# A change to a kernel

A Trainium2 kernel in raw Bass. Each change is traced through the code before it is run; then its result is given, and at the end why.

## The inputs

From the reference program:

~~~python
kernel_name = 'mk_conv_seq_d1_conv_nchw256_70c581'
~~~

The reference program's inputs, by name, type and shape:

~~~text
x: float32 [8, 256, 160, 160]
L0_conv_fusion_w: float32 [256, 1024]
L0_conv_fusion_b: float32 [256]
L0_conv_bn1_g: float32 [256]
L0_conv_bn1_b: float32 [256]
L0_conv_bn1_m: float32 [256]
L0_conv_bn1_v: float32 [256]
L0_conv_sa_w: float32 [1, 2, 7, 7]
L0_conv_ca_w1: float32 [16, 256]
L0_conv_ca_w2: float32 [256, 16]
L0_conv_proj_w: float32 [1024, 256]
L0_conv_proj_b: float32 [1024]
L0_conv_bn2_g: float32 [1024]
L0_conv_bn2_b: float32 [1024]
L0_conv_bn2_m: float32 [1024]
L0_conv_bn2_v: float32 [1024]
~~~

## The kernel

This version passes the check below.

~~~python
from contextlib import ExitStack
import concourse.bass as bass
from concourse import mybir
F32 = mybir.dt.float32
F32R = mybir.dt.float32r
BF16 = mybir.dt.bfloat16
ALU = mybir.AluOpType
ACT = mybir.ActivationFunctionType
AX = mybir.AxisListType
P = 128
EPS = 1e-5
ROWS = [6, 6, 6, 6, 6, 5, 5] * 2
EXTRA = 6
THIRD = 40
CPX = 800
class Slot:
    def __init__(self, k, tiles, lag, nt):
        self.k = k
        self.a = k < nt
        self.turn = 1 <= k <= nt
        self.c = lag <= k < nt + lag
        self.c_next = lag <= k + 1 < nt + lag
        self.load_next = k + 1 < nt
        self.load_second = k + 2 < nt
        self.b, self.t = divmod(k, tiles)
        self.u = k % 2
        self.kc = k - lag
        self.pc = self.kc % 2
        self.kn = self.kc + 1
        self.pn = self.kn % 2
        self.c_is_first = k == lag
        self.first_of_image = self.c and self.kc % tiles == 0
        self.next_is_first = self.c_next and self.kn % tiles == 0
        self.nb = self.b - 1
        self.phase = self.t if self.b >= 1 and self.t <= lag - tiles and self.nb < nt // tiles else None
def haar_block(nc, x, fusion_w, fusion_b, bn1_g, bn1_b, bn1_m, bn1_v, sa_w, ca_w1, ca_w2,
               proj_w, proj_b, bn2_g, bn2_b, bn2_m, bn2_v, out):
    B, C, H, W = x.shape
    H2, W2 = H // 2, W // 2
    CT = C // P
    TILES = len(ROWS)
    LAG = TILES + EXTRA
    NT = B * TILES
    RMAX = max(ROWS)
    PXM = RMAX * W2
    XPM = 4 * PXM
    NPX = H2 * W2
    RINGPX = 3 * THIRD * W2
    NCH = NPX // CPX
    HID = ca_w1.shape[0]
    OC = proj_w.shape[0]
    NB = OC // P
    KS = sa_w.shape[2]
    PAD = KS // 2
    HP = H2 + 2 * PAD
    NK = 2 * KS
    FIRST = [sum(ROWS[:t]) for t in range(TILES)]
    assert C == 2 * P and W2 == H2 <= P and sum(ROWS) == H2 == 2 * THIRD and PXM <= 512
    assert THIRD in FIRST and TILES % 2 == 0 and NPX % CPX == 0 and THIRD * W2 % CPX == 0 and NCH == 8
    x_v = x.rearrange("b (i p) h w -> b i p (h w)", p=P)
    out_v = out.rearrange("b (i p) h w -> b i p (h w)", p=P)
    sig_dram = nc.dram_tensor("sig_scratch", [1, NPX], F32, kind="Internal").ap()
    def px_of(k):
        return ROWS[k % TILES] * W2
    def ring_px(b, px, n):
        half, rest = divmod(px, THIRD * W2)
        at = (2 * b + half) % 3 * THIRD * W2 + rest
        return slice(at, at + n)
    def ring(k):
        b, t = divmod(k, TILES)
        return ring_px(b, FIRST[t] * W2, px_of(k))
    def dram(v, k, i):
        b, t = divmod(k, TILES)
        return v[b, i, :, 4 * FIRST[t] * W2:4 * (FIRST[t] + ROWS[t]) * W2]
    with ExitStack() as ctx:
        def sb(name, shape, dt=F32):
            return ctx.enter_context(nc.sbuf_tensor(name, shape, dt))
        def sem(name):
            return ctx.enter_context(nc.semaphore(name))
        fused = sb("fused", [P, CT, RINGPX])
        xin = sb("xin", [P, CT, XPM])
        x_hi = sb("x_hi", [P, CT, XPM], F32R)
        x_lo = sb("x_lo", [P, CT, XPM], F32R)
        xout = sb("xout", [P, 4, XPM])
        wf_hi = sb("wf_hi", [P, CT, 4, C], F32R)
        wf_lo = sb("wf_lo", [P, CT, 4, C], F32R)
        wp_hi = sb("wp_hi", [P, CT, OC], F32R)
        wp_lo = sb("wp_lo", [P, CT, OC], F32R)
        y_hi = sb("y_hi", [P, 2, CT, PXM], F32R)
        y_lo = sb("y_lo", [P, 2, CT, PXM], F32R)
        relu = sb("relu", [P, 2, PXM])
        sd = sb("sd", [P, 2, 2 * PXM])
        mx = sb("mx", [P, PXM])
        sm = sb("sm", [P, PXM])
        sigb = sb("sigb", [P, CPX])
        maps = sb("maps", [W2, 2, HP])
        band = sb("band", [W2, NK, W2])
        sig = sb("sig", [H2, W2])
        ident = sb("ident", [P, P])
        ones = sb("ones", [P, 2])
        squeeze = sb("squeeze", [P, CT, HID])
        excite = sb("excite", [HID, C])
        v1 = sb("v1", [P, 5, CT])
        v2 = sb("v2", [P, 5, NB])
        t1 = sb("t1", [P, 4, CT + NB])
        bias1 = t1[:, 3, 0:CT]
        bias2 = t1[:, 3, CT:CT + NB]
        nbias2 = sb("nbias2", [P, NB])
        both = sb("both", [P, 2, CT])
        part = sb("part", [P, 2, CT, NCH])
        pool = sb("pool", [P, CT, 2])
        hid = sb("hid", [HID, 2])
        logit = sb("logit", [P, CT])
        ch = sb("ch", [P, CT])
        eye_pad = relu[0:W2, 0, 0:W2 + 2 * PAD]
        taps = relu[0:W2, 1, 0:NK * KS]
        junk = relu[:, :, :].rearrange("p a b -> p (a b)").bitcast(BF16)[:, 0:CPX]
        stage = fused[:, 1, 2 * THIRD * W2:3 * THIRD * W2]
        stage2 = fused[:, 0, 2 * THIRD * W2:3 * THIRD * W2]
        fw = stage[:, 0:CT * 4 * C].rearrange("p (t q c) -> p t q c", t=CT, q=4)
        fh = xout[:, 0:3, :].rearrange("p a b -> p (a b)")[:, 0:CT * 4 * C].rearrange("p (t q c) -> p t q c", t=CT, q=4)
        pw = stage2[:, 0:NB * C].rearrange("p (t c) -> p t c", t=NB)
        tmp = xout[:, 3, 0:4 * C].rearrange("p (q c) -> p q c", q=4)
        tmp2 = stage2[:, 8 * C:12 * C].rearrange("p (q c) -> p q c", q=4)
        m1 = mx[0:HID, 0:C]
        m2 = sm[:, 0:CT * HID].rearrange("p (t h) -> p t h", t=CT)
        pp = [ctx.enter_context(nc.psum_tensor(f"pp{j}", [P, 512], F32)) for j in range(4)]
        pf = [ctx.enter_context(nc.psum_tensor(f"pf{j}", [P, 512], F32)) for j in range(2)]
        pm = ctx.enter_context(nc.psum_tensor("pm", [P, 1024], F32))
        MEANS = 896
        w_landed = sem("w_landed")
        v_landed = sem("v_landed")
        mlp_landed = sem("mlp_landed")
        taps_landed = sem("taps_landed")
        ident_ready = sem("ident_ready")
        pool_mem = sem("pool_mem")
        ones_ready = sem("ones_ready")
        var_ready = sem("var_ready")
        root_ready = sem("root_ready")
        dve_step = sem("dve_step")
        fh_ready = sem("fh_ready")
        pw_ready = sem("pw_ready")
        wf_psum = sem("wf_psum")
        wfhi_ready = sem("wfhi_ready")
        wflo_ready = sem("wflo_ready")
        wp_psum = sem("wp_psum")
        wphi_ready = sem("wphi_ready")
        wplo_ready = sem("wplo_ready")
        mlp_psum = sem("mlp_psum")
        mlp_ready = sem("mlp_ready")
        bias_ready = sem("bias_ready")
        band_pass = sem("band_pass")
        x_landed = [sem(f"x_landed{i}") for i in range(CT)]
        xhi_ready = [sem(f"xhi_ready{i}") for i in range(CT)]
        xlo_ready = [sem(f"xlo_ready{i}") for i in range(CT)]
        x_used0 = sem("x_used0")
        f_psum = sem("f_psum")
        f_ready = sem("f_ready")
        mx_ready = sem("mx_ready")
        sm_ready = sem("sm_ready")
        t_psum = sem("t_psum")
        map_ready = sem("map_ready")
        conv_psum = sem("conv_psum")
        sig_ready = sem("sig_ready")
        sig_stored = sem("sig_stored")
        sigb_landed = sem("sigb_landed")
        mult_done = sem("mult_done")
        csum_done = sem("csum_done")
        pool_ready = sem("pool_ready")
        hid_psum = sem("hid_psum")
        hid_ready = sem("hid_ready")
        logit_psum = sem("logit_psum")
        logit_ready = sem("logit_ready")
        ch_ready = sem("ch_ready")
        hi_ready = sem("hi_ready")
        lo_ready = sem("lo_ready")
        p_psum = sem("p_psum")
        r_ready = sem("r_ready")
        sd_ready = sem("sd_ready")
        cell_ready = sem("cell_ready")
        x_added = [sem(f"x_added{p}") for p in range(4)]
        stored = [sem(f"stored{p}") for p in range(4)]
        LL, LH, HL, HH = range(4)
        GATED = {1: (0, 1), 2: (2, 3), 3: (4, 5), 4: (6, 7)}
        LAST = LAG - TILES
        def need(eng, s, value):
            if value > 0:
                eng.wait_ge(s, value)
        slots = [Slot(k, TILES, LAG, NT) for k in range(NT + LAG)]
        def pairs(i, k):
            return xin[:, i, 0:4 * px_of(k)].rearrange("p (z w s) -> p s z w", w=W2, s=2)
        def halves(v, i, k):
            return v[:, i, 0:4 * px_of(k)].rearrange("p (s z w) -> p s z w", s=2, w=W2)
        block = ctx.enter_context(nc.Block())
        @block.sync
        def _(sp):
            sp.dma_start(fw, fusion_w.rearrange("(t p) (q c) -> p t q c", p=P, q=4)).then_inc(w_landed, 16)
            with nc.allow_non_contiguous_dma(reason="per-channel vectors"):
                for i, v in enumerate((fusion_b, bn1_g, bn1_b, bn1_m, bn1_v)):
                    sp.dma_start(v1[:, i, :], v.rearrange("(t p) -> p t", p=P)).then_inc(v_landed, 16)
            for i in range(CT):
                sp.dma_start(xin[:, i, 0:4 * px_of(0)], dram(x_v, 0, i)).then_inc(x_landed[i], 16)
            with nc.allow_non_contiguous_dma(reason="per-channel vectors"):
                for i, v in enumerate((proj_b, bn2_g, bn2_b, bn2_m, bn2_v)):
                    sp.dma_start(v2[:, i, :], v.rearrange("(t p) -> p t", p=P)).then_inc(v_landed, 16)
            sp.dma_start(pw, proj_w.rearrange("(t p) c -> p t c", p=P)).then_inc(w_landed, 16)
            sp.dma_start(m1, ca_w1).then_inc(mlp_landed, 16)
            with nc.allow_non_contiguous_dma(reason="short rows"):
                sp.dma_start(m2, ca_w2.rearrange("(t p) h -> p t h", p=P)).then_inc(mlp_landed, 16)
            sp.dma_start(taps, sa_w.rearrange("o m y x -> o (m y x)").to_broadcast([W2, NK * KS])
                         ).then_inc(taps_landed, 16)
            def load_x(k, i):
                sp.wait_ge(xlo_ready[i], k)
                sp.dma_start(xin[:, i, 0:4 * px_of(k)], dram(x_v, k, i)).then_inc(x_landed[i], 16)
            def store(kc, i):
                g = 2 * kc + i
                sp.wait_ge(x_added[g % 4], 16 * (g // 4 + 1))
                sp.dma_start(dram(out_v, kc, i), xout[:, g % 4, 0:4 * px_of(kc)]).then_inc(stored[g % 4], 16)
            def load_sig(s, c):
                need(sp, mult_done, CT * (NCH * s.nb + c))
                sp.dma_start(sigb[:, :], sig_dram[:, c * CPX:(c + 1) * CPX].to_broadcast([P, CPX])
                             ).then_inc(sigb_landed, 16)
            def body(s):
                if s.phase == 1:
                    need(sp, mult_done, CT * NCH * s.nb)
                    sp.wait_ge(sig_ready, s.nb + 1)
                    sp.dma_start(sig_dram.rearrange("o (h w) -> (o h) w", w=W2), sig[:, :]
                                 ).then_inc(sig_stored, 16)
                    sp.wait_ge(sig_stored, 16 * (s.nb + 1))
                if s.phase in GATED:
                    load_sig(s, GATED[s.phase][0])
                if s.load_second:
                    load_x(s.k + 2, 0)
                if s.c and not s.c_is_first:
                    store(s.kc - 1, 0)
                if s.phase in GATED:
                    load_sig(s, GATED[s.phase][1])
                if s.load_second:
                    load_x(s.k + 2, 1)
                if s.c and not s.c_is_first:
                    store(s.kc - 1, 1)
            for i in range(CT):
                load_x(1, i)
            for s in slots:
                body(s)
            for i in range(CT):
                store(NT - 1, i)
            for p in range(4):
                sp.wait_ge(stored[p], 16 * len(range(p, 2 * NT, 4)))
        @block.gpsimd
        def _(gp):
            nc.gpsimd.memset(ident[:, :], 0.0).then_inc(pool_mem, 1)
            nc.gpsimd.memset(eye_pad, 0.0).then_inc(pool_mem, 1)
            nc.gpsimd.memset(maps[:, :, :], 0.0).then_inc(ones_ready, 1)
            nc.gpsimd.memset(ones[:, :], 1.0).then_inc(ones_ready, 1)
            gp.wait_ge(pool_mem, 2)
            nc.gpsimd.affine_select(out=ident[:, :], in_=ident[:, :], compare_op=ALU.not_equal, fill=1.0,
                                    base=0, pattern=[[-1, P]], channel_multiplier=1).then_inc(ident_ready, 1)
            nc.gpsimd.affine_select(out=eye_pad, in_=eye_pad, compare_op=ALU.not_equal, fill=1.0,
                                    base=PAD, pattern=[[-1, W2 + 2 * PAD]], channel_multiplier=1
                                    ).then_inc(ident_ready, 1)
            def channel_sum(s):
                n = px_of(s.k)
                gp.wait_ge(f_ready, CT * (s.k + 1))
                gp.wait_ge(mx_ready, s.k + 1)
                need(gp, t_psum, s.k)
                nc.gpsimd.tensor_tensor(sm[:, 0:n], fused[:, 0, ring(s.k)], fused[:, 1, ring(s.k)],
                                        ALU.add).then_inc(sm_ready, 1)
            def add_x(kc, i):
                g = 2 * kc + i
                gp.wait_ge(cell_ready, 2 * (g + 1))
                nc.gpsimd.dma_start(xout[:, g % 4, 0:4 * px_of(kc)], dram(x_v, kc, i), accum_op=ALU.add
                                    ).then_inc(x_added[g % 4], 16)
            def body(s):
                if s.c:
                    add_x(s.kc, 0)
                if s.a:
                    channel_sum(s)
                if s.c:
                    add_x(s.kc, 1)
            for s in slots:
                body(s)
        @block.tensor
        def _(pe):
            pe.wait_ge(ident_ready, 1)
            pe.wait_ge(fh_ready, 8)
            for q in range(4):
                for i in range(CT):
                    for o in range(CT):
                        mm = pe.transpose(pp[q][:, (i * CT + o) * P:(i * CT + o + 1) * P],
                                          fh[:, o, q, i * P:(i + 1) * P], ident[:, :])
                mm.then_inc(wf_psum, 1)
            pe.wait_ge(pw_ready, 1)
            for q in range(4):
                bank = pf[q] if q < 2 else pm[:, (q - 2) * 512:(q - 1) * 512]
                for o in range(4):
                    mm = pe.transpose(bank[:, o * P:(o + 1) * P],
                                      pw[:, (q % 2) * 4 + o, (q // 2) * P:(q // 2 + 1) * P], ident[:, :])
                mm.then_inc(wp_psum, 1)
            pe.wait_ge(mlp_landed, 32)
            pe.wait_ge(wflo_ready, 1)
            for i in range(CT):
                pe.transpose(pp[0][:, i * HID:(i + 1) * HID], m1[:, i * P:(i + 1) * P], ident[0:HID, 0:HID])
            for i in range(CT):
                mm = pe.transpose(pp[0][0:HID, C + i * P:C + (i + 1) * P], m2[:, i, :], ident[:, :])
            mm.then_inc(mlp_psum, 1)
            pe.wait_ge(wflo_ready, 4)
            pe.wait_ge(wplo_ready, 4)
            pe.wait_ge(mlp_ready, 2)
            pe.wait_ge(ones_ready, 2)
            def project(s, i):
                g = 2 * s.kc + i
                n_px = px_of(s.kc)
                for n, j in enumerate((LH, LL, HH, HL)):
                    if j in (LH, HH):
                        need(pe, r_ready, 2 * g - 1 + n // 2)
                    else:
                        need(pe, sd_ready, 4 * g - 2 + n - 1)
                    cols = slice(j * C + i * P, j * C + (i + 1) * P)
                    for kt in range(CT):
                        for m, (w, y) in enumerate(((wp_hi, y_hi), (wp_lo, y_hi), (wp_hi, y_lo))):
                            mm = pe.matmul(pp[j][:, 0:n_px], w[:, kt, cols], y[:, s.pc, kt, 0:n_px],
                                           start=(kt == 0 and m == 0), stop=(kt == CT - 1 and m == 2))
                    mm.then_inc(p_psum, 1)
            def fusion(s, i):
                n_px = px_of(s.k)
                pe.wait_ge(xlo_ready[i], s.k + 1)
                xh, xl = (v[:, i, 0:4 * n_px].rearrange("p (s y e w) -> p s y e w", s=2, e=2, w=W2)
                          for v in (x_hi, x_lo))
                for q in range(4):
                    for o in range(CT):
                        if i == 0 and q == 0:
                            need(pe, f_ready, CT * (s.k - 1) + o + 1)
                        for m, (w, v) in enumerate(((wf_hi, xh), (wf_lo, xh), (wf_hi, xl))):
                            mm = pe.matmul(pf[o][:, 0:n_px].rearrange("p (y w) -> p y w", w=W2),
                                           w[:, i, q, o * P:(o + 1) * P], v[:, q % 2, :, q // 2, :],
                                           start=(i == 0 and q == 0 and m == 0),
                                           stop=(i == CT - 1 and q == 3 and m == 2))
                        if i == 0 and q == 3 and o == CT - 1:
                            mm.then_inc(x_used0, 1)
                        if i == CT - 1 and q == 3:
                            mm.then_inc(f_psum, 1)
            def turn(s):
                k = s.k - 1
                rows = ROWS[k % TILES]
                pe.wait_ge(mx_ready, k + 1)
                pe.wait_ge(sm_ready, k + 1)
                need(pe, map_ready, 2 * k)
                if s.phase == 1:
                    pe.wait_ge(sig_ready, s.nb + 1)
                if s.phase == LAST:
                    pe.wait_ge(logit_ready, s.nb + 1)
                for r in range(rows):
                    pe.transpose(pm[0:W2, r * P:(r + 1) * P], mx[:, r * W2:(r + 1) * W2], ident[:, :])
                for r in range(rows):
                    mm = pe.matmul(pm[0:W2, MEANS + r:MEANS + r + 1], sm[:, r * W2:(r + 1) * W2],
                                   ones[:, 0:1], start=True, stop=True)
                mm.then_inc(t_psum, 1)
            def body(s):
                if s.a:
                    fusion(s, 0)
                if s.phase == LAST:
                    pe.wait_ge(hid_ready, s.nb + 1)
                    for i in range(CT):
                        mm = pe.matmul(pm[:, 512 + 2 * i:514 + 2 * i], excite[:, i * P:(i + 1) * P], hid[:, :],
                                       start=True, stop=True)
                    mm.then_inc(logit_psum, 1)
                    if s.a:
                        fusion(s, 1)
                    if s.turn:
                        turn(s)
                if s.c:
                    pe.wait_ge(lo_ready, CT * (s.kc + 1))
                    project(s, 0)
                if s.phase != LAST:
                    if s.turn:
                        turn(s)
                    if s.a:
                        fusion(s, 1)
                if s.c:
                    project(s, 1)
                if s.phase == 0:
                    pe.wait_ge(map_ready, 2 * s.k)
                    pe.wait_ge(band_pass, KS * NK)
                    for j in range(NK):
                        mm = pe.matmul(pm[0:H2, 0:W2], maps[:, j // KS, j % KS:j % KS + H2], band[:, j, :],
                                       start=(j == 0), stop=(j == NK - 1))
                    mm.then_inc(conv_psum, 1)
                if s.phase == LAST - 1:
                    pe.wait_ge(pool_ready, 2 * (s.nb + 1))
                    if s.turn:
                        pe.wait_ge(map_ready, 2 * s.k)
                    for i in range(CT):
                        mm = pe.matmul(pm[0:HID, 0:2], squeeze[:, i, :], pool[:, i, :],
                                       start=(i == 0), stop=(i == CT - 1))
                    mm.then_inc(hid_psum, 1)
            for s in slots:
                body(s)
        @block.scalar
        def _(act):
            def x_upper(k, i):
                act.wait_ge(x_landed[i], 16 * (k + 1))
                need(act, *((x_used0, k) if i == 0 else (f_psum, CT * k)))
                nc.scalar.activation(halves(x_hi, i, k), pairs(i, k), ACT.Copy).then_inc(xhi_ready[i], 1)
            act.wait_ge(var_ready, 2)
            nc.scalar.activation(t1[:, 1, :], t1[:, 0, :], ACT.Sqrt).then_inc(root_ready, 1)
            for q in range(4):
                act.wait_ge(wf_psum, q + 1)
                nc.scalar.activation(wf_hi[:, :, q, :], pp[q][:, :].rearrange("p (i o) -> p i o", i=CT),
                                     ACT.Copy).then_inc(wfhi_ready, 1)
            for i in range(CT):
                x_upper(0, i)
            for q in range(4):
                act.wait_ge(wp_psum, q + 1)
                bank = pf[q][:, :] if q < 2 else pm[:, (q - 2) * 512:(q - 1) * 512]
                nc.scalar.activation(wp_hi[:, q // 2, (q % 2) * 512:(q % 2 + 1) * 512], bank,
                                     ACT.Copy).then_inc(wphi_ready, 1)
            act.wait_ge(mlp_psum, 1)
            nc.scalar.activation(squeeze[:, :, :].rearrange("p a b -> p (a b)"), pp[0][:, 0:CT * HID],
                                 ACT.Copy).then_inc(mlp_ready, 1)
            nc.scalar.activation(excite[:, :], pp[0][0:HID, C:2 * C], ACT.Copy).then_inc(mlp_ready, 1)
            act.wait_ge(bias_ready, 3)
            def relus(s, i):
                g = 2 * s.kc + i
                n_px = px_of(s.kc)
                if i == 1 and s.phase and s.phase - 1 in GATED:
                    act.wait_ge(csum_done, CT * (NCH * s.nb + GATED[s.phase - 1][1] + 1))
                for n, j in enumerate((LH, HH)):
                    act.wait_ge(p_psum, 4 * g + 1 + 2 * n)
                    need(act, sd_ready, 4 * g - 2 + 2 * n)
                    nc.scalar.activation(relu[:, n, 0:n_px], pp[j][:, 0:n_px], ACT.Relu,
                                         bias=bias2[:, j * CT + i:j * CT + i + 1]).then_inc(r_ready, 1)
            def chunk_means(s, c):
                act.wait_ge(mult_done, CT * (NCH * s.nb + c + 1))
                need(act, pool_ready, 2 * s.nb)
                need(act, sd_ready, 8 * s.kc + 4)
                for i in range(CT):
                    need(act, csum_done, CT * (NCH * s.nb + c) + i)
                    nc.scalar.activation(junk, fused[:, i, ring_px(s.nb, c * CPX, CPX)],
                                         ACT.Copy, scale=1.0 / NPX,
                                         accum_out=part[:, 0, i, c:c + 1]).then_inc(csum_done, 1)
            def upper(kc):
                n_px = px_of(kc)
                need(act, p_psum, 8 * (kc - 1))
                for i in range(CT):
                    nc.scalar.activation(y_hi[:, kc % 2, i, 0:n_px], fused[:, i, ring(kc)], ACT.Copy,
                                         scale=ch[:, i:i + 1]).then_inc(hi_ready, 1)
            def body(s):
                if s.phase == 1:
                    act.wait_ge(conv_psum, s.nb + 1)
                    need(act, sig_stored, 16 * s.nb)
                    nc.scalar.activation(sig[:, :], pm[0:H2, 0:W2], ACT.Sigmoid).then_inc(sig_ready, 1)
                if s.phase == LAST:
                    act.wait_ge(hid_psum, s.nb + 1)
                    nc.scalar.activation(hid[:, :], pm[0:HID, 0:2], ACT.Relu).then_inc(hid_ready, 1)
                if s.load_next:
                    x_upper(s.k + 1, 0)
                if s.phase == LAST:
                    act.wait_ge(logit_ready, s.nb + 1)
                    nc.scalar.activation(ch[:, :], logit[:, :], ACT.Sigmoid).then_inc(ch_ready, 1)
                    act.wait_ge(ch_ready, s.nb + 1)
                    upper(s.kc)
                elif s.c:
                    relus(s, 0)
                if s.c_next and not s.next_is_first and s.phase != LAST:
                    upper(s.kn)
                for c in GATED.get(s.phase - 1, ()) if s.phase else ():
                    chunk_means(s, c)
                if s.a:
                    for o in range(CT):
                        act.wait_ge(f_psum, CT * s.k + o + 1)
                        nc.scalar.activation(fused[:, o, ring(s.k)], pf[o][:, 0:px_of(s.k)], ACT.Relu,
                                             bias=bias1[:, o:o + 1]).then_inc(f_ready, 1)
                if s.load_next:
                    x_upper(s.k + 1, 1)
                if s.phase == LAST:
                    relus(s, 0)
                    upper(s.kn)
                if s.c:
                    relus(s, 1)
            for s in slots:
                body(s)
        @block.vector
        def _(dve):
            steps = [0]
            def link(ins):
                steps[0] += 1
                ins.then_inc(dve_step, 1)
                dve.wait_ge(dve_step, steps[0])
            dve.wait_ge(v_landed, 160)
            nc.vector.tensor_scalar(t1[:, 0, 0:CT], v1[:, 4, :], EPS, None, ALU.add).then_inc(var_ready, 1)
            nc.vector.tensor_scalar(t1[:, 0, CT:], v2[:, 4, :], EPS, None, ALU.add).then_inc(var_ready, 1)
            dve.wait_ge(var_ready, 2)
            dve.wait_ge(root_ready, 1)
            link(nc.vector.reciprocal(t1[:, 2, :], t1[:, 1, :]))
            link(nc.vector.tensor_tensor(t1[:, 2, :], t1[:, 2, :], t1[:, 0, :], ALU.mult))
            link(nc.vector.scalar_tensor_tensor(t1[:, 1, :], t1[:, 1, :], 0.0, t1[:, 2, :], ALU.add, ALU.add))
            link(nc.vector.tensor_scalar(t1[:, 1, :], t1[:, 1, :], 0.5, None, ALU.mult))
            link(nc.vector.reciprocal(t1[:, 2, :], t1[:, 1, :]))
            for v, cols in ((v1, slice(0, CT)), (v2, slice(CT, CT + NB))):
                link(nc.vector.tensor_tensor(t1[:, 2, cols], t1[:, 2, cols], v[:, 1, :], ALU.mult))
                link(nc.vector.tensor_tensor(t1[:, 3, cols], v[:, 0, :], v[:, 3, :], ALU.subtract))
                link(nc.vector.tensor_tensor(t1[:, 3, cols], t1[:, 3, cols], t1[:, 2, cols], ALU.mult))
                link(nc.vector.tensor_tensor(t1[:, 3, cols], t1[:, 3, cols], v[:, 2, :], ALU.add))
            link(nc.vector.tensor_scalar(t1[:, 2, :], t1[:, 2, :], 0.5, None, ALU.mult))
            dve.wait_ge(w_landed, 16)
            for o in range(CT):
                w = tmp if o == 0 else tmp2
                link(nc.vector.tensor_scalar(w[:, :, :], fw[:, o, :, :], t1[:, 2, o:o + 1], None, ALU.mult))
                for j in range(2):
                    nc.vector.tensor_tensor(fw[:, o, 2 * j, :], w[:, 2 * j, :], w[:, 2 * j + 1, :], ALU.add)
                    ins = nc.vector.tensor_tensor(fw[:, o, 2 * j + 1, :], w[:, 2 * j, :], w[:, 2 * j + 1, :],
                                                  ALU.subtract)
                link(ins)
                for r in range(2):
                    nc.vector.tensor_tensor(fh[:, o, 2 * r, :], fw[:, o, r, :], fw[:, o, 2 + r, :], ALU.add
                                            ).then_inc(fh_ready, 1)
                    ins = nc.vector.tensor_tensor(fh[:, o, 2 * r + 1, :], fw[:, o, r, :], fw[:, o, 2 + r, :],
                                                  ALU.subtract)
                    ins.then_inc(fh_ready, 1)
            for q in range(4):
                dve.wait_ge(wfhi_ready, q + 1)
                nc.vector.tensor_tensor(wf_lo[:, :, q, :], pp[q][:, :].rearrange("p (i o) -> p i o", i=CT),
                                        wf_hi[:, :, q, :].bitcast(F32), ALU.subtract).then_inc(wflo_ready, 1)
            dve.wait_ge(w_landed, 32)
            for t in range(NB):
                ins = nc.vector.tensor_scalar(pw[:, t, :], pw[:, t, :], t1[:, 2, CT + t:CT + t + 1], None, ALU.mult)
            ins.then_inc(pw_ready, 1)
            link(nc.vector.tensor_scalar(bias2, bias2, 0.5, None, ALU.mult))
            nc.vector.tensor_scalar(nbias2[:, :], bias2, -1.0, None, ALU.mult).then_inc(bias_ready, 1)
            ll, hl = bias2[:, LL * CT:LL * CT + CT], bias2[:, HL * CT:HL * CT + CT]
            nc.vector.tensor_tensor(both[:, 0, :], ll, hl, ALU.add).then_inc(bias_ready, 1)
            nc.vector.tensor_tensor(both[:, 1, :], ll, hl, ALU.subtract).then_inc(bias_ready, 1)
            dve.wait_ge(bias_ready, 3)
            for q in range(4):
                dve.wait_ge(wphi_ready, q + 1)
                bank = pf[q][:, :] if q < 2 else pm[:, (q - 2) * 512:(q - 1) * 512]
                cols = slice((q % 2) * 512, (q % 2 + 1) * 512)
                nc.vector.tensor_tensor(wp_lo[:, q // 2, cols], bank, wp_hi[:, q // 2, cols].bitcast(F32),
                                        ALU.subtract).then_inc(wplo_ready, 1)
            def x_lower(k, i):
                dve.wait_ge(xhi_ready[i], k + 1)
                nc.vector.tensor_tensor(halves(x_lo, i, k), pairs(i, k), halves(x_hi, i, k).bitcast(F32),
                                        ALU.subtract).then_inc(xlo_ready[i], 1)
            for i in range(CT):
                x_lower(0, i)
            def bands(dx):
                for j in range(NK):
                    tap = taps[:, j * KS + dx:j * KS + dx + 1]
                    eye = eye_pad[:, dx:dx + W2]
                    if dx == 0:
                        ins = nc.vector.tensor_scalar(band[:, j, :], eye, tap, None, ALU.mult)
                    else:
                        if j == 0:
                            dve.wait_ge(band_pass, NK * dx)
                        ins = nc.vector.scalar_tensor_tensor(band[:, j, :], eye, tap, band[:, j, :],
                                                             ALU.mult, ALU.add)
                    ins.then_inc(band_pass, 1)
            def butterflies(s, i):
                g = 2 * s.kc + i
                n_px = px_of(s.kc)
                for n, j in enumerate((LL, HL)):
                    dve.wait_ge(p_psum, 4 * g + 2 + 2 * n)
                    dve.wait_ge(r_ready, 2 * g + 1 + n)
                    rows = sd[:, n, 0:2 * n_px].rearrange("p (y e w) -> p y e w", e=2, w=W2)
                    p = pp[j][:, 0:n_px].rearrange("p (y w) -> p y w", w=W2)
                    q = relu[:, n, 0:n_px].rearrange("p (y w) -> p y w", w=W2)
                    need(dve, cell_ready, 2 * g)
                    low = nbias2[:, j * CT + i:j * CT + i + 1]
                    nc.vector.scalar_tensor_tensor(rows[:, :, 0, :], p, low, q, ALU.max, ALU.add
                                                   ).then_inc(sd_ready, 1)
                    nc.vector.scalar_tensor_tensor(rows[:, :, 1, :], p, low, q, ALU.max, ALU.subtract
                                                   ).then_inc(sd_ready, 1)
            def cells(s, i):
                g = 2 * s.kc + i
                n_px = px_of(s.kc)
                dve.wait_ge(sd_ready, 4 * (g + 1))
                need(dve, stored[g % 4], 16 * (g // 4))
                px = xout[:, g % 4, 0:4 * n_px].rearrange("p (y w c) -> p y w c", w=W2, c=2)
                s0 = sd[:, 0, 0:2 * n_px].rearrange("p (y w) -> p y w", w=W2)
                s1 = sd[:, 1, 0:2 * n_px].rearrange("p (y w) -> p y w", w=W2)
                for c, op in enumerate((ALU.add, ALU.subtract)):
                    nc.vector.scalar_tensor_tensor(px[:, :, :, c], s0, both[:, c, i:i + 1], s1, ALU.add, op
                                                   ).then_inc(cell_ready, 1)
            def gate(s, c):
                dve.wait_ge(sigb_landed, 16 * (NCH * s.nb + c + 1))
                if c == 0:
                    need(dve, pool_ready, 2 * s.nb)
                for i in range(CT):
                    f = fused[:, i, ring_px(s.nb, c * CPX, CPX)]
                    nc.vector.tensor_tensor_reduce(f, f, sigb[:, :], 1.0, 0.0, ALU.mult, ALU.max,
                                                   part[:, 1, i, c:c + 1]).then_inc(mult_done, 1)
            def lower(kc):
                n_px = px_of(kc)
                for i in range(CT):
                    dve.wait_ge(hi_ready, CT * kc + i + 1)
                    nc.vector.scalar_tensor_tensor(y_lo[:, kc % 2, i, 0:n_px], fused[:, i, ring(kc)],
                                                   ch[:, i:i + 1], y_hi[:, kc % 2, i, 0:n_px].bitcast(F32),
                                                   ALU.mult, ALU.subtract).then_inc(lo_ready, 1)
            def channel_max(s):
                n_px = px_of(s.k)
                dve.wait_ge(f_ready, CT * (s.k + 1))
                need(dve, t_psum, s.k)
                nc.vector.tensor_tensor(mx[:, 0:n_px], fused[:, 0, ring(s.k)], fused[:, 1, ring(s.k)],
                                        ALU.max).then_inc(mx_ready, 1)
            def spatial(s):
                t = (s.k - 1) % TILES
                rows = ROWS[t]
                at = slice(FIRST[t] + PAD, FIRST[t] + PAD + rows)
                dve.wait_ge(t_psum, s.k)
                nc.vector.tensor_reduce(maps[:, 1, at], pm[0:W2, 0:rows * P].rearrange("p (r c) -> p r c", r=rows),
                                        AX.X, ALU.max).then_inc(map_ready, 1)
                nc.vector.tensor_scalar(maps[:, 0, at], pm[0:W2, MEANS:MEANS + rows], 1.0 / C, None, ALU.mult
                                        ).then_inc(map_ready, 1)
            def body(s):
                ahead = s.phase == LAST
                if ahead:
                    dve.wait_ge(logit_psum, s.nb + 1)
                    nc.vector.tensor_reduce(logit[:, :], pm[:, 512:516].rearrange("p (i v) -> p i v", i=CT),
                                            AX.X, ALU.add).then_inc(logit_ready, 1)
                if s.load_next:
                    x_lower(s.k + 1, 0)
                if ahead:
                    lower(s.kc)
                if s.c and not ahead:
                    butterflies(s, 0)
                    cells(s, 0)
                if s.turn and not ahead:
                    spatial(s)
                if s.c_next and not s.next_is_first and not ahead:
                    lower(s.kn)
                if s.phase == LAST - 1:
                    dve.wait_ge(csum_done, CT * NCH * (s.nb + 1))
                    dve.wait_ge(mult_done, CT * NCH * (s.nb + 1))
                    nc.vector.tensor_reduce(pool[:, :, 0], part[:, 0, :, :], AX.X, ALU.add).then_inc(pool_ready, 1)
                    nc.vector.tensor_reduce(pool[:, :, 1], part[:, 1, :, :], AX.X, ALU.max).then_inc(pool_ready, 1)
                if ahead and s.turn:
                    spatial(s)
                if s.phase in GATED:
                    gate(s, GATED[s.phase][0])
                if s.a:
                    channel_max(s)
                if s.load_next:
                    x_lower(s.k + 1, 1)
                if ahead:
                    butterflies(s, 0)
                    cells(s, 0)
                    if s.c_next:
                        lower(s.kn)
                if s.c:
                    butterflies(s, 1)
                    cells(s, 1)
                if 1 <= s.k <= KS:
                    bands(s.k - 1)
                if s.phase in GATED:
                    gate(s, GATED[s.phase][1])
            dve.wait_ge(taps_landed, 16)
            dve.wait_ge(ident_ready, 2)
            for s in slots:
                body(s)
_INS = ["x"] + ["L0_conv_" + n for n in (
    "fusion_w", "fusion_b", "bn1_g", "bn1_b", "bn1_m", "bn1_v", "sa_w", "ca_w1", "ca_w2",
    "proj_w", "proj_b", "bn2_g", "bn2_b", "bn2_m", "bn2_v")]
def kernel(**inputs):
    import numpy as _np
    import concourse.bacc as _bacc
    from concourse import mybir as _mybir
    from concourse.bass_utils import run_bass_kernel_spmd as _run
    nc = _bacc.Bacc("TRN2", target_bir_lowering=False, num_devices=1, dynamic_dma_scratch_size=1024)
    arrays, args = {}, []
    for name in _INS:
        a = _np.ascontiguousarray(inputs[name])
        arrays[f"in_{name}_dram"] = a
        args.append(nc.dram_tensor(f"in_{name}_dram", a.shape, _mybir.dt.from_np(a.dtype), kind="ExternalInput").ap())
    shape = inputs["x"].shape
    args.append(nc.dram_tensor("out_0_dram", shape, _mybir.dt.float32, kind="ExternalOutput").ap())
    haar_block(nc, *args)
    r = _run(nc, [arrays], core_ids=[0])
    return r.results[0]["out_0_dram"]
~~~

## The check

Each version is built for the chip and then run in the instruction-level simulator with its race detector on. The run must end, and the outputs must be finite and agree with the reference within bounds. A version can fail by a data race, a semaphore race, a deadlock, NaN or inf, wrong values, a read of memory that it has not written, or a refusal by the build. The simulator fills memory that was never written with NaN and refuses most reads of bytes that still belong to an earlier tile.

## Change 1, to the kernel above

~~~diff
--- before.py
+++ after.py
@@ -100,8 +100,9 @@
         ones = sb("ones", [P, 2])
         squeeze = sb("squeeze", [P, CT, HID])
         excite = sb("excite", [HID, C])
-        v1 = sb("v1", [P, 5, CT])
-        v2 = sb("v2", [P, 5, NB])
+        vectors = sb("vectors", [P, 5 * (CT + NB)])
+        v1 = vectors[:, 0:5 * CT].rearrange("p (v t) -> p v t", v=5)
+        v2 = vectors[:, 5 * CT:5 * (CT + NB)].rearrange("p (v t) -> p v t", v=5)
         t1 = sb("t1", [P, 4, CT + NB])
         bias1 = t1[:, 3, 0:CT]
         bias2 = t1[:, 3, CT:CT + NB]
@@ -122,6 +123,7 @@
         pw = stage2[:, 0:NB * C].rearrange("p (t c) -> p t c", t=NB)
         tmp = xout[:, 3, 0:4 * C].rearrange("p (q c) -> p q c", q=4)
         tmp2 = stage2[:, 8 * C:12 * C].rearrange("p (q c) -> p q c", q=4)
+        vrows = stage2[0:5 * (CT + NB), 12 * C:12 * C + P]
         m1 = mx[0:HID, 0:C]
         m2 = sm[:, 0:CT * HID].rearrange("p (t h) -> p t h", t=CT)
         pp = [ctx.enter_context(nc.psum_tensor(f"pp{j}", [P, 512], F32)) for j in range(4)]
@@ -138,6 +140,8 @@
         var_ready = sem("var_ready")
         root_ready = sem("root_ready")
         dve_step = sem("dve_step")
+        v_psum = sem("v_psum")
+        v_ready = sem("v_ready")
         fh_ready = sem("fh_ready")
         pw_ready = sem("pw_ready")
         wf_psum = sem("wf_psum")
@@ -195,14 +199,13 @@
         @block.sync
         def _(sp):
             sp.dma_start(fw, fusion_w.rearrange("(t p) (q c) -> p t q c", p=P, q=4)).then_inc(w_landed, 16)
-            with nc.allow_non_contiguous_dma(reason="per-channel vectors"):
-                for i, v in enumerate((fusion_b, bn1_g, bn1_b, bn1_m, bn1_v)):
-                    sp.dma_start(v1[:, i, :], v.rearrange("(t p) -> p t", p=P)).then_inc(v_landed, 16)
+            for i, v in enumerate((fusion_b, bn1_g, bn1_b, bn1_m, bn1_v)):
+                sp.dma_start(vrows[i * CT:(i + 1) * CT, :], v.rearrange("(t p) -> t p", p=P)).then_inc(v_landed, 16)
+            for i, v in enumerate((proj_b, bn2_g, bn2_b, bn2_m, bn2_v)):
+                sp.dma_start(vrows[5 * CT + i * NB:5 * CT + (i + 1) * NB, :], v.rearrange("(t p) -> t p", p=P)
+                             ).then_inc(v_landed, 16)
             for i in range(CT):
                 sp.dma_start(xin[:, i, 0:4 * px_of(0)], dram(x_v, 0, i)).then_inc(x_landed[i], 16)
-            with nc.allow_non_contiguous_dma(reason="per-channel vectors"):
-                for i, v in enumerate((proj_b, bn2_g, bn2_b, bn2_m, bn2_v)):
-                    sp.dma_start(v2[:, i, :], v.rearrange("(t p) -> p t", p=P)).then_inc(v_landed, 16)
             sp.dma_start(pw, proj_w.rearrange("(t p) c -> p t c", p=P)).then_inc(w_landed, 16)
             sp.dma_start(m1, ca_w1).then_inc(mlp_landed, 16)
             with nc.allow_non_contiguous_dma(reason="short rows"):
@@ -283,6 +286,8 @@
         @block.tensor
         def _(pe):
             pe.wait_ge(ident_ready, 1)
+            pe.wait_ge(v_landed, 160)
+            pe.transpose(pm[:, 0:5 * (CT + NB)], vrows, ident[0:5 * (CT + NB), 0:5 * (CT + NB)]).then_inc(v_psum, 1)
             pe.wait_ge(fh_ready, 8)
             for q in range(4):
                 for i in range(CT):
@@ -290,23 +295,23 @@
                         mm = pe.transpose(pp[q][:, (i * CT + o) * P:(i * CT + o + 1) * P],
                                           fh[:, o, q, i * P:(i + 1) * P], ident[:, :])
                 mm.then_inc(wf_psum, 1)
-            pe.wait_ge(pw_ready, 1)
-            for q in range(4):
-                bank = pf[q] if q < 2 else pm[:, (q - 2) * 512:(q - 1) * 512]
-                for o in range(4):
-                    mm = pe.transpose(bank[:, o * P:(o + 1) * P],
-                                      pw[:, (q % 2) * 4 + o, (q // 2) * P:(q // 2 + 1) * P], ident[:, :])
-                mm.then_inc(wp_psum, 1)
-            pe.wait_ge(mlp_landed, 32)
-            pe.wait_ge(wflo_ready, 1)
-            for i in range(CT):
-                pe.transpose(pp[0][:, i * HID:(i + 1) * HID], m1[:, i * P:(i + 1) * P], ident[0:HID, 0:HID])
-            for i in range(CT):
-                mm = pe.transpose(pp[0][0:HID, C + i * P:C + (i + 1) * P], m2[:, i, :], ident[:, :])
-            mm.then_inc(mlp_psum, 1)
+            def prepare_late():
+                pe.wait_ge(pw_ready, 1)
+                for q in range(4):
+                    for o in range(4):
+                        mm = pe.transpose(pp[q][:, o * P:(o + 1) * P],
+                                          pw[:, (q % 2) * 4 + o, (q // 2) * P:(q // 2 + 1) * P], ident[:, :])
+                    mm.then_inc(wp_psum, 1)
+                pe.wait_ge(mlp_landed, 32)
+                for i in range(CT):
+                    pe.transpose(pm[:, 512 + i * HID:512 + (i + 1) * HID], m1[:, i * P:(i + 1) * P],
+                                 ident[0:HID, 0:HID])
+                for i in range(CT):
+                    mm = pe.transpose(pm[0:HID, 640 + i * P:640 + (i + 1) * P], m2[:, i, :], ident[:, :])
+                mm.then_inc(mlp_psum, 1)
+                pe.wait_ge(wplo_ready, 4)
+                pe.wait_ge(mlp_ready, 2)
             pe.wait_ge(wflo_ready, 4)
-            pe.wait_ge(wplo_ready, 4)
-            pe.wait_ge(mlp_ready, 2)
             pe.wait_ge(ones_ready, 2)
             def project(s, i):
                 g = 2 * s.kc + i
@@ -394,7 +399,9 @@
                         mm = pe.matmul(pm[0:HID, 0:2], squeeze[:, i, :], pool[:, i, :],
                                        start=(i == 0), stop=(i == CT - 1))
                     mm.then_inc(hid_psum, 1)
-            for s in slots:
+            body(slots[0])
+            prepare_late()
+            for s in slots[1:]:
                 body(s)
         @block.scalar
         def _(act):
@@ -410,15 +417,15 @@
                                      ACT.Copy).then_inc(wfhi_ready, 1)
             for i in range(CT):
                 x_upper(0, i)
-            for q in range(4):
-                act.wait_ge(wp_psum, q + 1)
-                bank = pf[q][:, :] if q < 2 else pm[:, (q - 2) * 512:(q - 1) * 512]
-                nc.scalar.activation(wp_hi[:, q // 2, (q % 2) * 512:(q % 2 + 1) * 512], bank,
-                                     ACT.Copy).then_inc(wphi_ready, 1)
-            act.wait_ge(mlp_psum, 1)
-            nc.scalar.activation(squeeze[:, :, :].rearrange("p a b -> p (a b)"), pp[0][:, 0:CT * HID],
-                                 ACT.Copy).then_inc(mlp_ready, 1)
-            nc.scalar.activation(excite[:, :], pp[0][0:HID, C:2 * C], ACT.Copy).then_inc(mlp_ready, 1)
+            def prepare_late():
+                for q in range(4):
+                    act.wait_ge(wp_psum, q + 1)
+                    nc.scalar.activation(wp_hi[:, q // 2, (q % 2) * 512:(q % 2 + 1) * 512], pp[q][:, :],
+                                         ACT.Copy).then_inc(wphi_ready, 1)
+                act.wait_ge(mlp_psum, 1)
+                nc.scalar.activation(squeeze[:, :, :].rearrange("p a b -> p (a b)"), pm[:, 512:512 + CT * HID],
+                                     ACT.Copy).then_inc(mlp_ready, 1)
+                nc.scalar.activation(excite[:, :], pm[0:HID, 640:640 + C], ACT.Copy).then_inc(mlp_ready, 1)
             act.wait_ge(bias_ready, 3)
             def relus(s, i):
                 g = 2 * s.kc + i
@@ -478,7 +485,9 @@
                     upper(s.kn)
                 if s.c:
                     relus(s, 1)
-            for s in slots:
+            body(slots[0])
+            prepare_late()
+            for s in slots[1:]:
                 body(s)
         @block.vector
         def _(dve):
@@ -487,7 +496,9 @@
                 steps[0] += 1
                 ins.then_inc(dve_step, 1)
                 dve.wait_ge(dve_step, steps[0])
-            dve.wait_ge(v_landed, 160)
+            dve.wait_ge(v_psum, 1)
+            nc.vector.tensor_scalar(vectors[:, :], pm[:, 0:5 * (CT + NB)], 0.0, None, ALU.add).then_inc(v_ready, 1)
+            dve.wait_ge(v_ready, 1)
             nc.vector.tensor_scalar(t1[:, 0, 0:CT], v1[:, 4, :], EPS, None, ALU.add).then_inc(var_ready, 1)
             nc.vector.tensor_scalar(t1[:, 0, CT:], v2[:, 4, :], EPS, None, ALU.add).then_inc(var_ready, 1)
             dve.wait_ge(var_ready, 2)
@@ -518,10 +529,6 @@
                     ins = nc.vector.tensor_tensor(fh[:, o, 2 * r + 1, :], fw[:, o, r, :], fw[:, o, 2 + r, :],
                                                   ALU.subtract)
                     ins.then_inc(fh_ready, 1)
-            for q in range(4):
-                dve.wait_ge(wfhi_ready, q + 1)
-                nc.vector.tensor_tensor(wf_lo[:, :, q, :], pp[q][:, :].rearrange("p (i o) -> p i o", i=CT),
-                                        wf_hi[:, :, q, :].bitcast(F32), ALU.subtract).then_inc(wflo_ready, 1)
             dve.wait_ge(w_landed, 32)
             for t in range(NB):
                 ins = nc.vector.tensor_scalar(pw[:, t, :], pw[:, t, :], t1[:, 2, CT + t:CT + t + 1], None, ALU.mult)
@@ -533,11 +540,15 @@
             nc.vector.tensor_tensor(both[:, 1, :], ll, hl, ALU.subtract).then_inc(bias_ready, 1)
             dve.wait_ge(bias_ready, 3)
             for q in range(4):
-                dve.wait_ge(wphi_ready, q + 1)
-                bank = pf[q][:, :] if q < 2 else pm[:, (q - 2) * 512:(q - 1) * 512]
-                cols = slice((q % 2) * 512, (q % 2 + 1) * 512)
-                nc.vector.tensor_tensor(wp_lo[:, q // 2, cols], bank, wp_hi[:, q // 2, cols].bitcast(F32),
-                                        ALU.subtract).then_inc(wplo_ready, 1)
+                dve.wait_ge(wfhi_ready, q + 1)
+                nc.vector.tensor_tensor(wf_lo[:, :, q, :], pp[q][:, :].rearrange("p (i o) -> p i o", i=CT),
+                                        wf_hi[:, :, q, :].bitcast(F32), ALU.subtract).then_inc(wflo_ready, 1)
+            def prepare_late():
+                for q in range(4):
+                    dve.wait_ge(wphi_ready, q + 1)
+                    cols = slice((q % 2) * 512, (q % 2 + 1) * 512)
+                    nc.vector.tensor_tensor(wp_lo[:, q // 2, cols], pp[q][:, :], wp_hi[:, q // 2, cols].bitcast(F32),
+                                            ALU.subtract).then_inc(wplo_ready, 1)
             def x_lower(k, i):
                 dve.wait_ge(xhi_ready[i], k + 1)
                 nc.vector.tensor_tensor(halves(x_lo, i, k), pairs(i, k), halves(x_hi, i, k).bitcast(F32),
@@ -656,7 +667,9 @@
                     gate(s, GATED[s.phase][1])
             dve.wait_ge(taps_landed, 16)
             dve.wait_ge(ident_ready, 2)
-            for s in slots:
+            body(slots[0])
+            prepare_late()
+            for s in slots[1:]:
                 body(s)
 _INS = ["x"] + ["L0_conv_" + n for n in (
     "fusion_w", "fusion_b", "bn1_g", "bn1_b", "bn1_m", "bn1_v", "sa_w", "ca_w1", "ca_w2",
~~~

### Trace

1. The diff in order.
- `v1` and `v2` become views of one tile `vectors` [P, 50], with CT=2 and NB=8.
- `vrows` is new: partitions 0:50, columns 3072:3200 of `stage2`.
- Semaphores `v_psum` and `v_ready` are new.
- SP: the ten vector DMAs now go into `vrows`, all before the x loads.
- PE: waits `v_landed` 160 and transposes `vrows` into `pm[:, 0:50]`. The wp and MLP transposes move into `prepare_late()`, with wp now in `pp[q]` and the MLP results in `pm` columns 512 and up. PE calls it after `body(slots[0])`.
- ACT: the wp_hi, squeeze and excite copies move into its own `prepare_late()`, after slot 0.
- DVE: copies `pm[:, 0:50]` to `vectors`. The wf_lo loop moves behind the pw scaling, and wp_lo moves into `prepare_late()` after slot 0.

2. Does `vrows` fit, and is all of it written? `stage2` has THIRD*W2 = 40*80 = 3200 columns and 12*256+128 = 3200, so the slice ends exactly at the edge. `pw` uses 0:2048 and `tmp2` uses 2048:3072, so neither overlaps. The first five DMAs fill rows 0..9 and the other five fill rows 10..49, 50 rows in all. Row `i*CT+t` becomes column `i*CT+t`, which is `v1[:, i, t]`. Row `10+i*8+t` becomes `v2[:, i, t]`. The layout agrees.

3. Is the transpose legal and ordered? The input is [50,128], the identity is [50,50] and the output is [128,50] fp32 inside bank 0 of `pm`. PE waits `v_landed` at 160 = 10*16, the full total, so no partial count can meet it. DVE waits `v_psum` 1, writes `vectors`, then waits `v_ready` 1 before `v1[:, 4, :]` is read. That also satisfies the Trainium skill's VectorE page, which says the pipeline drain does not make a same-engine read-after-write safe. Closed.

4. Does the reordered prologue cycle? DVE produces `fh_ready` 8 without needing PE beyond `v_psum`. PE then gives `wf_psum` 1..4, and ACT, having passed `var_ready` 2, gives `wfhi_ready` 1..4. DVE scales `pw` after `w_landed` 32, raises `bias_ready` to 3, then raises `wflo_ready` to 4. PE waits `wflo_ready` 4 and `ones_ready` 2 and enters slot 0. ACT has issued `x_upper(0, i)` and waits only `bias_ready` 3. No wait points backwards.

5. Slot 0 and the late block, for liveness. PE runs `fusion(s, 0)` then `fusion(s, 1)`: `x_used0` 1, `f_psum` 2. ACT gives `f_ready` 2 and the x_hi of tile 1. DVE runs `x_lower(1, 0)`, `channel_max`, `x_lower(1, 1)`. Tile 1 loads need `xlo_ready[i]` 1, already produced. Then PE needs `pw_ready` 1, which is set, and `mlp_landed` 32, from DMAs that SP issued before its slots. ACT answers `wp_psum`, DVE answers `wphi_ready`, and PE ends on `wplo_ready` 4 and `mlp_ready` 2. No hang.

6. Are the PSUM banks free for the late block? `pp[0..3]` last held wf. PE passed `wflo_ready` 4, after both ACT and DVE had read them. `pf` is no longer used by wp, so slot 0's fusion has it alone. `pm` bank 1 takes the MLP results at 512 and 640:896, below MEANS = 896. PE waits `mlp_ready` 2 before `turn` at slot 1. Bank 0's vector read precedes `fh_ready`. These accesses are ordered.

7. Are the SBUF sources of the late transposes still intact after slot 0? `pw` is in `fused[:, 0, 6400:8448]`. `ring(0)` covers 0:480, and the last third is first written for image 1 at k=14, far behind `wp_psum`. The weights are safe.

8. The same question for `m1` and `m2`. The lines are `m1 = mx[0:HID, 0:C]` and `m2 = sm[:, 0:CT * HID]`. In slot 0, `s.a` is true, so DVE issues `channel_max`: `dve.wait_ge(f_ready, CT * (s.k + 1))`, that is 2, and `need(dve, t_psum, 0)`, which emits nothing. It writes `mx[:, 0:480]`, covering every byte of `m1`. GpSimd's `channel_sum` waits `f_ready` 2 and `mx_ready` 1 and has no `t_psum` wait either. It writes `sm[:, 0:480]`, which covers `m2`.

9. Who orders those writes against the MLP transposes? Before the change PE read `m1` and `m2` ahead of its first fusion. `f_psum`, hence `f_ready`, hence both writers, followed the reads by the in-order matmul queue and its semaphores. Now PE finishes slot 0's fusion and raises `f_psum` to 2 first. In its `prepare_late()` it waits `pw_ready` 1, set before slot 0, and `mlp_landed` 32, and then reads `m1` and `m2`. Neither wait concerns `mx_ready` or `sm_ready`. `wplo_ready` 4, which would imply that `channel_max` was issued earlier, is waited only after the reads. So nothing puts the DVE write before the PE read, and nothing puts the read before the write.

10. The DMAs into `mx` and `sm` are the other accesses to those bytes. Their completion is `mlp_landed`, waited on only by PE in the late block. `f_ready` 2 comes from a path that needs w, v and x landings, not `mlp_landed`. So `mlp_landed` does not order the DMA write to `mx` before `channel_max`, nor the `m2` DMA before `channel_sum`. Issue order on SP alone does not help, but DVE has waited `taps_landed` 16, from a later SP DMA on the same 16 engines, and the DMA page of the Trainium skill says that each engine's increment lands only after its earlier writes.

11. What would the values be? If the max and sum land first, PE transposes activations as attention weights and `squeeze` and `excite` are garbage. These are finite wrong values, but they depend on the schedule, while the missing edges exist on every schedule.

12. Weighing: the vector transpose, bank moves and semaphore counts hold. The moved MLP reads lost the order that slot 0's `mx` and `sm` writes relied on. The forecast is a reported data race on `mx` or `sm` in slot 0, ahead of any output comparison.

Verdict before the run: it fails with a data race (chance of passing: 3 in 100).

### Result

The version failed with a semaphore race.

~~~text
SemaphoreRace: DVE (I-19471) waits for semaphore $100 w_landed >= 16, which can be met by SP (I-52) (incremented it to 16) and also by SP (I-65) (incremented it to 32): on hardware the wait may pass after either.
~~~

## Trying a fix

DVE waits for `w_landed >= 16`, meaning the `fw` load, SP I-52. SP I-65, the `pw` load, raises the same semaphore to 32, and SP waits for nothing between the two. Packets may spread over engines, so the second load's increments are ordered neither after the wait nor after the first load's increments. Both loads are old lines; what set the report off is likely the replacement of the element-wise vector DMAs that stood between them. A repair must make 16 mean `fw` alone. A second semaphore does so without stalling SP. The later wait for 32 moves to it. Steps 8 and 9 found a separate fault: slot 0 overwrites `m1` and `m2` before the late transposes. They can take storage that slot 0 leaves alone; `stage` beyond `fw` is free until slot 14.

~~~diff
--- before.py
+++ after.py
@@ -125,6 +125,6 @@
         tmp2 = stage2[:, 8 * C:12 * C].rearrange("p (q c) -> p q c", q=4)
         vrows = stage2[0:5 * (CT + NB), 12 * C:12 * C + P]
-        m1 = mx[0:HID, 0:C]
-        m2 = sm[:, 0:CT * HID].rearrange("p (t h) -> p t h", t=CT)
+        m1 = stage[0:HID, 8 * C:9 * C]
+        m2 = stage[:, 9 * C:9 * C + CT * HID].rearrange("p (t h) -> p t h", t=CT)
         pp = [ctx.enter_context(nc.psum_tensor(f"pp{j}", [P, 512], F32)) for j in range(4)]
         pf = [ctx.enter_context(nc.psum_tensor(f"pf{j}", [P, 512], F32)) for j in range(2)]
@@ -132,4 +132,5 @@
         MEANS = 896
         w_landed = sem("w_landed")
+        pw_landed = sem("pw_landed")
         v_landed = sem("v_landed")
         mlp_landed = sem("mlp_landed")
@@ -207,5 +208,5 @@
             for i in range(CT):
                 sp.dma_start(xin[:, i, 0:4 * px_of(0)], dram(x_v, 0, i)).then_inc(x_landed[i], 16)
-            sp.dma_start(pw, proj_w.rearrange("(t p) c -> p t c", p=P)).then_inc(w_landed, 16)
+            sp.dma_start(pw, proj_w.rearrange("(t p) c -> p t c", p=P)).then_inc(pw_landed, 16)
             sp.dma_start(m1, ca_w1).then_inc(mlp_landed, 16)
             with nc.allow_non_contiguous_dma(reason="short rows"):
@@ -530,5 +531,5 @@
                                                   ALU.subtract)
                     ins.then_inc(fh_ready, 1)
-            dve.wait_ge(w_landed, 32)
+            dve.wait_ge(pw_landed, 16)
             for t in range(NB):
                 ins = nc.vector.tensor_scalar(pw[:, t, :], pw[:, t, :], t1[:, 2, CT + t:CT + t + 1], None, ALU.mult)
~~~

Each weight semaphore now has one DMA and one full-count wait, so no other increment can meet either wait. `m1` takes columns 2048:2304 of `stage` and `m2` starts at 2304, clear of `fw`; both fit in 3200 columns. Slot 0 writes only ring columns 0:480, and PE reads both before slot 1, while this third is refilled from slot 14. The remaining risk is another hidden race in the rearranged prologue or the PSUM moves; the traced edges there appear complete. Chance of passing: 88 in 100.

The patched version passed the check.

The run passed; the patched version was not run on a chip. The pass does not test the `m1`/`m2` hunk alone. The patch cures the shared count, adds no wait and gives up nothing of the change. "A repair must make 16 mean `fw` alone" is too strong: holding the `pw` load behind DVE's wait would serve. "before the late transposes" is also too strong: those accesses were unordered. The trigger remains a guess.

## Why change 1 failed

The DMA page of the Trainium skill decides the chip's side: a DMA adds its 16 in per-engine parts, and two DMAs in flight on one semaphore can fill the count before the first has landed. Fifteen engines' shares of `fw` plus one of `pw` make 16, so a chip could scale stale `fw`. In the passing kernel nothing ordered `pw`'s increments after the wait either, but DVE's wait for `v_landed` 160 there covered element-wise vector DMAs over 128 partitions, issued behind `fw` on SP.

The trace in hindsight. Step 4 missed the fault. It wrote "DVE scales `pw` after `w_landed` 32" and never tested `dve.wait_ge(w_landed, 16)`. Step 3 had asked whether a partial count could meet the `v_landed` wait, but the question was not put to `w_landed`, and step 12 then said that "semaphore counts hold", which is false. The data race that step 12 forecast is not what the run reported. The printed SP block shows two increments of `w_landed` with only DMA issues between them, against a DVE wait at the lower value. The change reorders the issues between the two and adds work ahead of that wait.

The second fault, in steps 8 and 9, stands by the code, but no run reported it: the failing run stopped on another message. The patched version does not have it, since `m1` and `m2` now lie in `stage` from column 8*C = 2048, where `fw` ends.

To carry over. When a change reorders DMA issues or moves the consumer's wait, check every DMA semaphore shared by several loads: unless an earlier wait already shows that the counted load has landed, a wait below the total needs an edge that orders the later load's increments after the wait or after the increments it counts, or else the later load needs a semaphore of its own, and an earlier pass of the check does not prove that such an edge exists.
